# A change to a kernel

A Trainium2 kernel in raw Bass. Each change is traced through the code before it is run; then its result is given, and at the end why.

## The inputs

The reference program's inputs, by name, type and shape:

~~~text
x: float32 [2048, 64]
adj: int32 [2048, 2048]
L0_gnn_W: float32 [64, 64]
L0_gnn_a: float32 [128, 1]
L1_gnn_W: float32 [64, 64]
L1_gnn_a: float32 [128, 1]
L2_gnn_W: float32 [2, 64, 64]
L2_gnn_lin_w: float32 [2, 128, 32]
L2_gnn_lin_b: float32 [2, 32]
L2_gnn_attn: float32 [2, 32, 1]
L2_gnn_mlp_w: float32 [192, 64]
L2_gnn_mlp_b: float32 [64]
L3_gnn_w_k: float32 [64, 8]
L3_gnn_w_q: float32 [64, 8]
~~~

## The kernel

This version passes the check below. Parts that the changes do not touch are left out, as marked.

~~~python
import math
from contextlib import ExitStack
import concourse.bass as bass
from concourse import mybir
P = 128
N = 2048
F = 64
NB = N // P
CH = 1024
NCH = N // CH
CB = CH // P
HB = CB // 2
BANK = 512
U = 4
GAT = 4
# ... lines 16 to 18 left out
WIN = 32
# ... lines 20 to 22 left out
SPAN = WIN * EXPS * 128 * (1 - 2.0 ** -12)
SLOPE = 0.2
FIX = GAT
REACH = 8.1
LEAN = 5.5 * 128
PARTS = 3
KR = PARTS * PARTS * EMB
# ... lines 30 to 32 left out
for _name, _width in (("ident", P), ("center", P), ("pick", 2), ("wt", GAT * 2 * (F + 2)),
                      ("half", 2), ("win", WIN), ("wTt", GAT * P), ("av", GAT * 2), ("lwT", 2 * P), ("atv", 2),
# ... lines 35 to 41 left out
def program(nc, xT_d, cst_d, late_d, adjT_d, out_d):
# ... lines 43 to 46 left out
    with ctx:
        def sb(name, shape, dt=f32):
            return ctx.enter_context(nc.sbuf_tensor(name, shape, dt))
        def ps(name, shape):
            return ctx.enter_context(nc.psum_tensor(name, shape, f32))
        def sem(name):
            return ctx.enter_context(nc.semaphore(name))
# ... lines 54 to 61 left out
        aB = sb("aB", [P, N])
        KQ = wB[:].bitcast(bf16).rearrange("p (c t n) -> p c t n", c=NCH, t=2)
        accf = aB
        row3 = sb("row3", [PARTS, CH], bf16)
# ... lines 66 to 73 left out
        ident, center, pick = const("ident"), const("center"), const("pick")
        wt = const("wt").rearrange("p (l k) -> p l k", l=GAT)
        wt4 = const("wt").rearrange("p (l h f) -> p l h f", l=GAT, h=2)
        half = const("half")
        mw = const("mw").rearrange("p (t f) -> p t f", t=3)
        wkq, mb, win = const("wkq"), const("mb"), const("win")
        restore = const("restore")
        wTt = const("wTt")[0:F].rearrange("p (l k) -> p l k", l=GAT)
        av = const("av")[0:F].rearrange("p (l t) -> p l t", l=GAT)
        lwT = const("lwT")[0:32].rearrange("p (l k) -> p l k", l=2)
        atv, lbv = const("atv")[0:32], const("lbv")[0:32]
# ... lines 85 to 90 stand in the diff
        mhalf = sb("mhalf", [P, CB])
        lnS = sb("lnS", [P, 1])
        cb = sb("cb", [P, 2])
        x = sb("x", [P, NCH, BANK])
        xq = sb("xq", [P, NCH, BANK])
        hq = sb("hq", [P, NCH, BANK])
        g = sb("g", [P, NCH, BANK])
        h0 = sb("h0", [P, NCH, BANK])
        h1 = sb("h1", [P, NCH, BANK])
        sS = sb("sS", [P, BANK])
        pS = big[:, 5 * N:5 * N + CH].bitcast(f32)
# ... lines 102 to 107 left out
        sq = sb("sq", [P, NCH, BANK])
        Wh = [sb(f"Wh{k}", [P, NB, F]) for k in range(2)]
        level = sb("level", [P, NB, WIN], bf16)
        gridz = sb("gridz", [P, NB, WIN])
        code = gridz[:].rearrange("p b w -> p (b w)")
        uv = [sb(f"uv{k}", [P, NB, 2]) for k in range(2)]
        v8 = [sb(f"v8{k}", [P, NB]) for k in range(2)]
        v2 = [sb(f"v2{k}", [P, NB]) for k in range(2)]
        vext = sb("vext", [P, 2])
        rowx = sb("rowx", [2, 1])
        diag2 = sb("diag2", [2, 2])
        rng = sb("rng", [P, 4])
        wsq = sb("wsq", [F, FIX])
        normsq = sb("normsq", [P, FIX])
        norm = sb("norm", [P, FIX])
        bound = sb("bound", [P, FIX])
        step = sb("step", [P, FIX])
# ... lines 125 to 130 stand in the diff
        rr = sb("rr", [P, NB])
        ff = sb("ff", [P, NB])
        ffk = sb("ffk", [P, NB])
        wS = sb("wS", [P, CB])
        r1 = sb("r1", [P, CB])
        r2 = sb("r2", [P, CB])
        w3 = sb("w3", [P, NB, PARTS], bf16)
        kq = sb("kq", [P, CB, 2, EMB])
        kqr = sb("kqr", [P, CB, 2, EMB])
        parts = sb("parts", [P, CB, 2, PARTS, EMB], bf16)
        Kst = sb("Kst", [P, CB, KPAD], bf16)
# ... lines 142 to 149 left out
        X = [ps(f"X{k}", [P, CH]) for k in range(2)]
        PROD = [ps(f"PROD{k}", [P, BANK]) for k in range(2)]
        S = ps("S", [P, BANK])
        M = ps("M", [P, BANK])
# ... lines 154 to 163 left out
        consts = sem("consts")
# ... lines 165 to 181 left out
        wrow_ready = sem("wrow_ready")
        wB_psum = sem("wB_psum")
        wB_ready = sem("wB_ready")
# ... lines 185 to 190 left out
        level_ready = sem("level_ready")
        nv_param = sem("nv_param")
        wsquare_ready = sem("wsquare_ready")
        reachsq_ready = sem("reachsq_ready")
        reach_ready = sem("reach_ready")
        wsq_ready = sem("wsq_ready")
        norm_psum = sem("norm_psum")
        normsq_ready = sem("normsq_ready")
        norm_ready = sem("norm_ready")
        top_psum = sem("top_psum")
# ... lines 201 to 206 stand in the diff
        p_free = sem("p_free")
        p_added = sem("p_added")
        prod_done = sem("prod_done")
        s_copied = sem("s_copied")
        p_copied = sem("p_copied")
        sum_psum = sem("sum_psum")
        rec_ready = sem("rec_ready")
        rec_psum = sem("rec_psum")
        om_ready = sem("om_ready")
        t_ready = sem("t_ready")
# ... lines 217 to 244 left out
        q_psum = sem("q_psum")
        z_ready = sem("z_ready")
        zT_psum = sem("zT_psum")
        y_ready = sem("y_ready")
        out_ready = sem("out_ready")
        TURN = [(PROD[0], PROD[1]), (M, PROD[1])]
        LOWER = [(M, S), (M, PROD[1])]
        LAG = 5
        back = [X[0][:, BANK:CH], M[:]]
        ADD_BEHIND = ({3: (1,), 6: (4,), 8: (5,), 12: (10,)}, {3: (1,), 5: (2, 3), 7: (4,)})
# ... lines 255 to 261 stand in the diff
            return ((0, 1, 4, 5, 10), (0, 1, 2, 3, 4))[c_all % NCH]
        def first_sum(c_all):
            return next(k for k in range(1, NB, 2) if k not in added(c_all))
        def added_by(c_all, k):
            return ADDS * (c_all - 1) + max(added(c_all).index(k), 1)
        def kept(c, k):
            return att[c][:, (k + CB) % NB if c == 0 else k, :]
        def blocks(c, hh):
            return slice(CB * c + HB * hh, CB * c + HB * (hh + 1))
# ... lines 271 to 279 stand in the diff
            return (X[1][:, 0:BANK] if n % 2 == 0 else M, EB[n % 2])[hh]
        def slot(n):
            return stage[:, SLOT_OF[n], :] if SLOT_OF[n] < 8 else aB[:, CH:N].bitcast(i32)
        def uses(n):
            return sum(1 for m in range(n + 1) if SLOT_OF[m] == SLOT_OF[n])
        def by_dve(n):
            return n < NB and n % 3 == 0
        def copies_by_dve(n):
            return sum(1 for m in range(n + 1) if by_dve(m))
        def copies_by_act(n):
# ... lines 290 to 294 left out
        def feat(hh):
            return slice(F * hh, F * (hh + 1))
        def cols(c):
            return slice(c * CH, (c + 1) * CH)
        def half_cols(c, hh):
            return slice(c * CH + hh * BANK, c * CH + (hh + 1) * BANK)
# ... lines 301 to 308 left out
                        sp.wait_ge(adj8_dve, copies_by_dve(held[-1]))
                b = n % NB
                sp.dma_start(slot(n), adjT_d[b * P:(b + 1) * P, cols(n // NB)]).then_inc(ld_adj[SLOT_OF[n]], 16)
            sp.dma_start(late[:], late_d).then_inc(ld_late, 16)
            for c in range(NCH):
                sp.wait_ge(out_ready, c + 1)
                sp.dma_start(out_d[c], x[:, c, :]).then_inc(st_out, 16)
            sp.wait_ge(st_out, 16 * NCH)
        @block.gpsimd
        def _(pool):
# ... lines 319 to 324 stand in the diff
            pool.memset(Kst[:], 0.0).then_inc(consts, 1)
            pool.wait_ge(consts, N_C)
            n_root = [0]
            def inverse_root(dst, src):
                n_root[0] += 1
                pool.wait_ge(var_ready, n_root[0])
                pool.tensor_tensor(dst, src, mhalf[:], ALU.pow).then_inc(r_ready, 1)
            def below_one(c):
                pool.tensor_scalar(xq[:, c, :], x[:, c, :], -1.0, None, ALU.add).then_inc(xq_ready, 1)
            def mix_terms(c):
                pool.wait_ge(h0_ready, c + 1)
                pool.tensor_scalar(xq[:, c, :], h0[:, c, :], SLOPE, -(1 - SLOPE), ALU.mult, ALU.add).then_inc(xq_ready, 1)
# ... lines 337 to 341 left out
            pool.tensor_tensor(norm[:], normsq[:], mhalf[:, 0:FIX], ALU.pow).then_inc(norm_ready, 1)
# ... lines 343 to 358 left out
        def _(act):
            act.dma_start(cst[:], cst_d).then_inc(ld_c, 16)
            act.wait_ge(consts, N_C)
            def square(n):
                act.wait_ge(d_psum, n + 1)
                act.activation(sq[:, n % 2, :], centred(n)[:], ACT.Square).then_inc(sq_ready, 1)
            def w_row(n):
                act.wait_ge(wrow_psum, n + 1)
                act.activation(row3[:], EB[n % 2][:].bitcast(bf16)[0:PARTS, :], ACT.Copy).then_inc(wrow_ready, 1)
            def w_broadcast(n):
                c = n % 2
                act.wait_ge(wB_psum, n + 1)
                for hh in range(2):
                    act.activation(wB[:, half_cols(c, hh)], row_bank(n, hh)[:], ACT.Copy).then_inc(wB_ready, 1)
# ... lines 373 to 381 stand in the diff
                if t >= U:
                    act.wait_ge(p_free, (t - U) // 2 + 1)
                    if (t - U) % NB in added((t - U) // NB):
                        act.wait_ge(p_added, added_by((t - U) // NB, (t - U) % NB))
                    if (t - U) % NB >= NB - 2:
                        act.wait_ge(prod_done, (t - U) // NB + 1)
                act.activation(prob[:, t % U, :], X[t % 2][:], ACT.Exp, bias=v2[l % 2][:, k:k + 1]).then_inc(p_ready, 1)
            def sum_copy(l, c):
                act.wait_ge(p_free, (NCH * l + c + 1) * NB // 2)
                act.activation(sS[:], S[:], ACT.Copy).then_inc(s_copied, 1)
                act.wait_ge(prod_done, NCH * l + c + 1)
                act.activation(pS, PROD[c][:], ACT.Copy).then_inc(p_copied, 1)
            def elu_exp(l, c):
# ... lines 395 to 398 left out
                elif 5 <= n <= 6:
                    act.wait_ge(h_ready, n - 4)
                elif n == 7:
# ... lines 402 to 404 left out
                else:
                    ins = act.activation(eo, om, ACT.Exp, bias=lnS[:, 0:1])
# ... lines 407 to 422 left out
            def adjacency8(n):
                b, part = n % NB, cols(n // NB)
                act.wait_ge(adj_ready, n + 1)
                act.activation(adj[:, b, part], nadj[:, b, part], ACT.Identity, bias=1.0,
# ... lines 427 to 429 left out
            w_row(0)
            w_broadcast(0)
            adjacency8(4)
            adjacency8(5)
            w_row(1)
            w_broadcast(1)
            for n in range(7, NB):
                if not by_dve(n):
                    adjacency8(n)
            for l in range(GAT):
# ... lines 440 to 446 stand in the diff
                if l:
                    w_row(2 * l + 1)
                for k in range(NB):
                    exponential(l, 0, k)
                    if l == 0 and k % 2 and k < 12:
                        adjacency8(NB + 3 + k)
                        adjacency8(NB + 4 + k)
                    if l == 0 and k == 13:
# ... lines 455 to 460 stand in the diff
                    exponential(l, 1, k)
                    if k == 1:
                        sum_copy(l, 0)
                    if k == 6:
                        elu_exp(l, 0)
                    if k == 11 and l < 2:
                        square(2 * l + 2)
                    if k == 11 and l == 3:
                        square(2 * GAT - 2)
                    if k == 13 and l == 3:
# ... lines 471 to 479 left out
            def stored(c, k):
                s = NB * c + k
                act.wait_ge(s_ready, s + 1)
                act.activation(kept(c, k), X[s % 2][:], ACT.Copy).then_inc(s_stored, 1)
            def lower_row(c):
                act.wait_ge(low_psum, c + 1)
                for b in range(2):
                    act.activation(accf[:, half_cols(c, b)], LOWER[c][b][:], ACT.Copy).then_inc(low_ready, 1)
# ... lines 488 to 495 left out
            def reciprocal_copy(c):
                act.wait_ge(rowrec_psum, c + 1)
                act.activation(recB[c], (M, X[0])[c][:, 0:BANK], ACT.Copy).then_inc(recB_ready, 1)
# ... lines 499 to 505 left out
            square(2 * GAT - 1)
# ... lines 507 to 536 left out
        def _(pe):
            pe.wait_ge(consts, N_C)
# ... lines 539 to 547 left out
            for l in range(GAT):
# ... lines 549 to 552 left out
            def repeat(bank_of, count):
                for _ in range(count):
                    pe.matmul(bank_of[:, 0:BANK], bigI[:], nadj[:, 0, 0:BANK], start=True, stop=True)
            def centre(n):
# ... lines 557 to 559 left out
                elif n % 2 == 0:
# ... lines 561 to 593 left out
            def w_rows(n):
                c = n % 2
                pe.wait_ge(w3_ready, n + 1)
                for b in range(CB):
                    last = pe.transpose(EB[c][:].bitcast(bf16)[0:PARTS, b * P:(b + 1) * P], w3[:, CB * c + b, :], identb[:])
                last.then_inc(wrow_psum, 1)
            def w_broadcast(n):
                c = n % 2
                pe.wait_ge(wrow_ready, n + 1)
                for hh in range(2):
                    last = pe.matmul(row_bank(n, hh)[:], ones3[:], row3[:, hh * BANK:(hh + 1) * BANK], start=True, stop=True)
# ... lines 605 to 610 stand in the diff
                    last = pe.matmul(EB[c][feat(hh), bb * P:(bb + 1) * P], col, ident, start=True, stop=True)
                last.then_inc(rb_psum, 1)
            def reach_row():
                pe.wait_ge(vext_ready, 1)
                pe.wait_ge(p_copied, 5)
                pe.transpose(PROD[0][0:2, 0:P], vext[:], ident).then_inc(vrow_psum, 1)
            def reach_spread():
                pe.wait_ge(diag_ready, 1)
                pe.matmul(PROD[0][:, 0:2], onef2[:], diag2[:], start=True, stop=True).then_inc(range_psum, 1)
            def early_levels(l, lo, hi):
                pe.wait_ge(level_ready, 2 * l)
                pe.wait_ge(wh_ready, 2 * (2 * l + 1))
                for jb in range(lo, hi):
                    for q in range(4):
                        pe.matmul(M[WIN * q:WIN * (q + 1), :], level[:, jb, :],
                                  adj[:, jb, q * BANK:(q + 1) * BANK], start=jb == 0, stop=False)
            def top_levels(l):
                pe.wait_ge(level_ready, 2 * l + 1)
                pe.wait_ge(wB_ready, 2 * (2 * l + 1))
                for jb in range(CB if l else 0, NB):
                    if l == 0:
                        chunk_levels(0, jb)
                        continue
                    for q in range(4):
                        last = pe.matmul(M[WIN * q:WIN * (q + 1), :], level[:, jb, :],
                                         adj[:, jb, q * BANK:(q + 1) * BANK], start=jb == 0, stop=jb == NB - 1)
                if l:
                    last.then_inc(top_psum, 1)
                if l == 2:
                    root_broadcast(0)
                elif l:
                    repeat(X[0], 4)
# ... lines 643 to 649 stand in the diff
                else:
                    pe.wait_ge(adj8_act, copies_by_act(NB * c + jb))
                for q in range(2 * c, 2 * c + 2):
                    last = pe.matmul(M[WIN * q:WIN * (q + 1), :], level[:, jb, :],
# ... lines 654 to 663 stand in the diff
            def mask(l, c, k):
                t = NB * (NCH * l + c) + k
                pe.wait_ge(x_written, t + 1)
                for hh in range(2):
                    for side in range(2):
                        last = pe.matmul(X[t % 2][feat(side), hh * BANK:(hh + 1) * BANK], bigI[:, feat(side)],
                                         nadj[:, k, half_cols(c, hh)], start=False, stop=True, skip_group_check=True)
                last.then_inc(x_masked, 1)
            def products(l, c, k):
                t = NB * (NCH * l + c) + k
                pe.wait_ge(p_ready, t + 1)
                for hh in range(2):
                    last = pe.matmul(PROD[c][feat(hh), :], Wh[l % 2][:, k, :], prob[:, t % U, hh * BANK:(hh + 1) * BANK],
# ... lines 677 to 681 left out
            def sums(l, c, k):
# ... lines 683 to 690 left out
                for strip in range(4):
                    tile, hh = t - 1 + strip // 2, strip % 2
                    src = acc[c] if tile == t - 1 and k - 1 in added(c_all) else prob[:, tile % U, :]
                    last = pe.matmul(S[32 * strip:32 * strip + 32, :], onesf[:, 0:32],
                                     src[:, hh * BANK:(hh + 1) * BANK], start=k == first_sum(c_all),
# ... lines 696 to 751 left out
            pe.matmul(X[1][:, 0:FIX], onesf[0:F, 0:1].broadcast_to([F, P]), wsq[:], start=True,
                      stop=True).then_inc(norm_psum, 1)
            for n in range(NCH):
                features(n)
            for n in range(NCH):
                w_rows(n)
                w_broadcast(n)
            for l in range(GAT):
                top_levels(l)
                if l:
                    w_rows(2 * l + 1)
                repeat(M, 17 if l else 8)
# ... lines 764 to 770 stand in the diff
                    for p in range(NB // 2):
                        k = 2 * p
                        if p == 0 and l == 2:
                            pe.wait_ge(h0_ready, c + 1)
                        if c and p == NB // 2 - 1:
                            pe.wait_ge(p_ready, NB * (NCH * l + c + 1))
                            sums(l, c, k + 1)
                            products(l, c, k)
                            total(l, 1)
                            products(l, c, k + 1)
                            continue
                        if l == 0 and c == 0:
                            products(0, 0, k)
                            products(0, 0, k + 1)
                            if p == 6:
                                shift_products(0, 2, 4)
# ... lines 787 to 793 left out
                                mask(0, 1, 0)
                                mask(0, 1, 1)
                            continue
                        for i in range(2):
                            products(l, c, k + i)
                            if p < NB // 2 - 1:
                                mask(l, c, k + 2 + i)
                            else:
                                mask(l, 1, i)
                        sums(l, c, k + 1)
# ... lines 804 to 810 stand in the diff
                            total(l, 0)
                        if p == 1:
                            reciprocal_rows(l, 0)
                        if l < 2:
                            if p == 4:
                                centre(2 * l + 2)
                            if p == 5:
                                variances(2 * l + 2)
                        if l < 3:
                            if p == 2 and l == 2:
# ... lines 821 to 837 left out
                if l == 3:
                    repeat(X[0], 2)
# ... lines 840 to 842 left out
                if l < 2:
# ... lines 844 to 851 left out
                    repeat(X[0], 2)
                if l == 2:
# ... lines 854 to 857 left out
                    repeat(X[0], 4)
            def score(s):
# ... lines 860 to 862 left out
                for hh in range(2):
                    pe.matmul(X[s % 2][:, hh * BANK:(hh + 1) * BANK], bigI[:], nadj[:, jb, half_cols(c, hh)],
                              start=True, stop=False)
                for hh in range(2):
                    last = pe.matmul(X[s % 2][:, hh * BANK:(hh + 1) * BANK],
                                     KQ[0:KPAD, jb // CB, 1, (jb % CB) * P:(jb % CB + 1) * P],
                                     KQ[0:KPAD, c, 0, hh * BANK:(hh + 1) * BANK], start=False, stop=True)
# ... lines 870 to 882 left out
            def propagate(out, c, src, jb):
                for hh in range(2):
                    last = pe.matmul(out[feat(hh), :], src[:, jb, :], kept(c, jb)[:, hh * BANK:(hh + 1) * BANK],
# ... lines 886 to 892 left out
            def row_totals(c):
                pe.wait_ge(rowsum_ready, c + 1)
                for bb in range(HB):
                    last = pe.matmul((M, X[0])[c][:, 2 * bb:2 * bb + 2], sT[:, bb * P:(bb + 1) * P],
                                     ident[:, F - 1::F], start=True, stop=True)
                last.then_inc(rowsum_psum, 1)
            def spread_totals(c):
                pe.wait_ge(rowrec_ready, c + 1)
                for b in range(CB):
                    hh, bb = b % 2, b // 2
                    col = rec8[:, b:b + 1].broadcast_to([P, F])
                    last = pe.matmul((M, X[0])[c][feat(hh), bb * P:(bb + 1) * P], col, ident, start=True, stop=True)
                last.then_inc(rowrec_psum, 1)
            def turn(n):
# ... lines 907 to 909 left out
                for bb in range(HB):
                    rows = z[n % 2][:, bb * P:(bb + 1) * P]
                    if n < NCH:
                        last = pe.matmul(back[n % 2][:, bb * P:(bb + 1) * P], rows, restore, start=True, stop=True)
                    else:
                        last = pe.transpose(back[n % 2][:, bb * P:(bb + 1) * P], rows, ident)
# ... lines 916 to 965 left out
            for q in range(1, 4):
                for c in range(NCH):
                    n = NCH * q + c
                    for jb in range(NB):
# ... lines 970 to 977 left out
                        last = propagate(PROD[c] if q % 2 == 0 else X[1][:, c * BANK:(c + 1) * BANK], c, Y[(q + 1) % 2], jb)
# ... lines 979 to 989 left out
        def _(dve):
            steps = [0]
            def link(ins):
                steps[0] += 1
                ins.then_inc(dve_step, 1)
                dve.wait_ge(dve_step, steps[0])
# ... lines 996 to 1000 left out
            def split(src, dst):
                link(dve.tensor_copy(dst[0], src))
                link(dve.tensor_tensor(r1[:], src, dst[0], ALU.subtract))
                link(dve.tensor_copy(dst[1], r1[:]))
                link(dve.tensor_tensor(r2[:], r1[:], dst[1], ALU.subtract))
# ... lines 1006 to 1009 left out
            def variance(n):
                c = n % 2
                dve.wait_ge(var_psum, n + 1)
                dve.tensor_scalar(var[:, CB * c:CB * (c + 1)].rearrange("p (h b) -> p h b", h=2),
                                  sums_of(n)[:, 300:300 + CB].rearrange("p (b h) -> p h b", h=2), 1.0 / F, 1e-5,
                                  ALU.mult, ALU.add).then_inc(var_ready, 1)
# ... lines 1016 to 1019 left out
            def features(n):
# ... lines 1021 to 1025 left out
                for i in range(2):
                    raw = feature_block(n, i)[:, :, :, F:F + 2]
                    if lf < 3:
                        scale = quarter(rr, c, i).unsqueeze(3).broadcast_to([P, 2, 2, 2])
                        link(dve.tensor_tensor(dst[:, :, i, :, :], raw, scale, ALU.mult))
                    else:
                        link(dve.tensor_copy(dst[:, :, i, :, :], raw))
            def feature_rows(n, i):
# ... lines 1034 to 1036 left out
                if lf < 3:
                    scale = quarter(rr, c, i).unsqueeze(3).broadcast_to([P, 2, 2, F])
                    ins = dve.tensor_tensor(dst, raw, scale, ALU.mult)
# ... lines 1040 to 1042 left out
            def row_parts(n):
                lf, c = n // 2, n % 2
                u = uv[lf % 2][:, CB * c:CB * (c + 1), 0]
                if lf < 2:
                    link(dve.tensor_scalar(wS[:], u, -(1 - SLOPE), None, ALU.mult))
                else:
                    link(dve.tensor_scalar(wS[:], u, cb[:, lf - 2:lf - 1], -(1 - SLOPE), ALU.add, ALU.mult))
                signal(split(wS[:], [w3[:, CB * c:CB * (c + 1), k] for k in range(PARTS)]), w3_ready, n + 1)
            def value_levels(l):
# ... lines 1052 to 1054 left out
                dve.tensor_scalar(v8[par][:], v, 1 - SLOPE, None, ALU.mult)
                dve.tensor_scalar(v2[par][:], v, SLOPE, None, ALU.mult)
            def block_levels(l, lo, hi):
                v = uv[l % 2][:, lo:hi, 1]
                link(dve.scalar_tensor_tensor(gridz[:, lo:hi, :], v.unsqueeze(2).broadcast_to([P, hi - lo, WIN]),
                                              istep[:, l:l + 1], win.unsqueeze(1).broadcast_to([P, hi - lo, WIN]),
                                              ALU.mult, ALU.add))
                dve.tensor_scalar(level[:, lo:hi, :].bitcast(i16), gridz[:, lo:hi, :], 0.0, float(TOP), ALU.max,
                                  ALU.min).then_inc(level_ready, 1)
            def reach_maximum():
                dve.wait_ge(wsquare_ready, 1)
                link(dve.tensor_reduce(rowsq[:], g[:].rearrange("p c (b f) -> p (c b) f", f=F), AX.X, ALU.add))
                dve.tensor_reduce(vext[:, 0:1], rowsq[:], AX.X, ALU.max)
                dve.tensor_reduce(vext[:, 1:2], rowsq[:], AX.X, ALU.max).then_inc(vext_ready, 1)
            def reach_diagonal():
                dve.wait_ge(vrow_psum, 1)
                link(dve.tensor_reduce(rowx[:], PROD[0][0:2, 0:P], AX.X, ALU.max))
                dve.tensor_scalar(diag2[:], ident[0:2, 0:2], rowx[:], None, ALU.mult).then_inc(diag_ready, 1)
            def reach_square():
                dve.wait_ge(range_psum, 1)
                dve.tensor_scalar(rng[:, 0:1], PROD[0][:, 0:1], 1e-30, None, ALU.max).then_inc(reachsq_ready, 1)
            def reach_bound():
                dve.wait_ge(reach_ready, 1)
                link(dve.tensor_tensor(reach[:], reach[:], rng[:, 0:1], ALU.mult))
                link(dve.tensor_scalar(reach[:], reach[:], (1 - SLOPE) * 1.001 / REACH, SLOPE, ALU.mult, ALU.add))
                link(dve.tensor_scalar(bound[:, 3:4], bound[:, 3:4], reach[:], None, ALU.mult))
                link(dve.tensor_scalar(step[:, 3:4], bound[:, 3:4], 2.0 / SPAN, None, ALU.mult))
                link(dve.reciprocal(istep[:, 3:4], step[:, 3:4]))
# ... lines 1083 to 1088 stand in the diff
                dve.tensor_tensor(wsq[:], dst, dst, ALU.mult).then_inc(wsq_ready, 1)
            def weight_norms():
                dve.wait_ge(norm_psum, 1)
                dve.tensor_scalar(normsq[:], X[1][:, 0:FIX], 1e-30, None, ALU.max).then_inc(normsq_ready, 1)
            def value_bounds():
                dve.wait_ge(norm_ready, 1)
                link(dve.tensor_tensor(bound[:], norm[:], normsq[:], ALU.mult))
                link(dve.tensor_scalar(bound[:], bound[:], REACH, None, ALU.mult))
                link(dve.tensor_scalar(step[:], bound[:], 2.0 / SPAN, None, ALU.mult))
                link(dve.reciprocal(istep[:], step[:]))
# ... lines 1099 to 1104 stand in the diff
                                  ALU.min).then_inc(code_ready, 1)
            def low_rows(l, c, hh):
# ... lines 1107 to 1124 stand in the diff
                c_all = NCH * l + c
                t = NB * c_all + k
                dve.wait_ge(p_ready, t + 1)
                if k == 1:
                    ins = dve.tensor_tensor(acc[c], prob[:, (t - 1) % U, :], prob[:, t % U, :], ALU.add)
                else:
                    dve.wait_ge(p_added, added_by(c_all, k) - 1)
                    ins = dve.tensor_tensor(acc[c], acc[c], prob[:, t % U, :], ALU.add)
                ins.then_inc(p_added, 1)
            def reciprocals(l, c):
                n = NCH * l + c
                dve.wait_ge(sum_psum, n + 1)
                dve.reciprocal(rec8[:], EA[c][:, 0:CB]).then_inc(rec_ready, 1)
            def falling(l, c):
# ... lines 1139 to 1141 left out
                dve.scalar_tensor_tensor(om, pS, 0.0, EA[c][:], ALU.min, ALU.mult).then_inc(om_ready, 1)
            def rising(l, c):
                dve.wait_ge(rec_psum, NCH * l + c + 1)
                dve.wait_ge(p_copied, NCH * l + c + 1)
                signal(dve.scalar_tensor_tensor(rp, pS, 0.0, EA[c][:], ALU.max, ALU.mult), rp_ready, NCH * l + c + 1)
            def shifted(l, c):
                n = NCH * l + c
                s = 1.0 if l < 2 else 1 - SLOPE
                dve.wait_ge(xq_ready, min(n, 4 + c) + 1)
                signal(dve.scalar_tensor_tensor(tb, rp, s, xq[:, c, :], ALU.mult, ALU.add), t_ready, n + 1)
            def activated(l, c):
                n = NCH * l + c
                dve.wait_ge(e_ready, n + 1)
                ins = dve.tensor_tensor((x, x, h1)[l][:, c, :], tb, eo, ALU.add)
                if l < 2:
                    signal(ins, x_new, n + 1)
                else:
                    signal(ins, h_ready, n - 3)
            def input_rows(c):
                dve.wait_ge(rb_psum, c + 1)
                signal(dve.tensor_tensor(h0[:, c, :], g[:, c, :], EB[c][:], ALU.mult), h0_ready, c + 1)
            def mlp_rows(c):
                dve.wait_ge(ld_late, 16)
                dve.wait_ge(mlp_psum, c + 1)
                ins = dve.scalar_tensor_tensor(x[:, c, :], EB[c][:], mb, x[:, c, :], ALU.add, ALU.add)
                signal(ins, x_new, 2 * 2 + c + 1)
            def norms(c):
                dve.wait_ge(kq_psum, c + 1)
                dve.wait_ge(r_ready, 7 + 2 * c)
                b = slice(CB * c, CB * (c + 1))
                link(dve.tensor_tensor(var[:, b].rearrange("p (h b) -> p h b", h=2),
                                       EB[c][:, 0:CB].rearrange("p (b h) -> p h b", h=2),
                                       rr[:, b].rearrange("p (h b) -> p h b", h=2), ALU.mult))
                link(dve.tensor_tensor(var[:, b], var[:, b], rr[:, b], ALU.mult))
                dve.tensor_scalar(var[:, b], var[:, b], 1e-24, None, ALU.max).then_inc(var_ready, 1)
            def keys_scaled(c):
                dve.wait_ge(r_ready, 8 + 2 * c)
                b = slice(CB * c, CB * (c + 1))
                link(dve.tensor_tensor(ff[:, b], ff[:, b], rr[:, b], ALU.mult))
                link(dve.tensor_scalar(ffk[:, b], ff[:, b], 1.0 / math.sqrt(EMB), None, ALU.mult))
# ... lines 1182 to 1185 left out
                dve.tensor_tensor(new[:, :, :, 0, :], raw[:, :, :, 0:EMB], spread(ffk), ALU.mult)
                link(dve.tensor_tensor(new[:, :, :, 1, :], raw[:, :, :, EMB:], spread(ff), ALU.mult))
            def keys_split(c):
                link(dve.tensor_copy(parts[:, :, :, 0, :], kq[:]))
                link(dve.tensor_tensor(kqr[:], kq[:], parts[:, :, :, 0, :], ALU.subtract))
                link(dve.tensor_copy(parts[:, :, :, 1, :], kqr[:]))
                link(dve.tensor_tensor(kqr[:], kqr[:], parts[:, :, :, 1, :], ALU.subtract))
                link(dve.tensor_copy(parts[:, :, :, 2, :], kqr[:]))
                if c:
                    dve.wait_ge(kT_psum, c)
                Ks = Kst[:, :, 0:KR].rearrange("p n (a r) -> p n a r", a=PARTS)
                Qs = Qst[:, :, 0:KR].rearrange("p n (a b e) -> p n a b e", a=PARTS, b=PARTS)
                for t in range(PARTS):
# ... lines 1199 to 1201 left out
            def first_rows(c):
                dve.wait_ge(y0_psum, c + 1)
                b = slice(CB * c, CB * (c + 1))
# ... lines 1205 to 1208 left out
                dve.tensor_tensor(new, old, scale, ALU.mult).then_inc(y0_ready, 1)
            dve.wait_ge(consts, N_C)
            dve.wait_ge(ld_c, 16)
            dve.tensor_copy(identb[:], ident).then_inc(dve_const, 1)
            dve.tensor_scalar(bigI[:], ident, BIG, None, ALU.mult).then_inc(dve_const, 1)
# ... lines 1214 to 1217 left out
            for hh in range(2):
                dve.tensor_copy(wt4[feat(hh), :, hh, F:F + 2],
                                M[feat(hh), 16:16 + 2 * GAT].rearrange("p (l t) -> p l t", l=GAT)).then_inc(prep_ready, 1)
            weight_squares()
            dve.memset(Qst[:], 0.0).then_inc(dve_const, 1)
            def mask_words(n):
                dve.wait_ge(ld_adj[SLOT_OF[n]], 16 * uses(n))
                dve.tensor_scalar(nadj[:, n % NB, cols(n // NB)], slot(n), 0, -1.0, ALU.is_gt, ALU.add).then_inc(adj_ready, 1)
# ... lines 1226 to 1250 left out
            for l in range(GAT):
# ... lines 1252 to 1256 left out
                    for i in range(2):
                        feature_rows(2 * l + 1, i)
                    if l < 3:
                        shifted(l - 1, 1)
                if l == 0:
                    for n in range(NB - 1, NB + 2):
                        mask_words(n)
                top_codes(l + 2 if l else 1, slice(0, P if l else P // 2))
                if l == 0:
                    for n in range(NB + 2, NB + 4):
# ... lines 1267 to 1279 stand in the diff
                        if k <= 10:
                            for n in range(NB + (5 if k > 1 else 4) + k, NB + 6 + (k if k else -1)):
                                mask_words(n)
                        if k == 13:
                            top_codes(2, slice(P // 2, P))
                        if k == NB - 1:
                            for hh in range(2):
                                target_first(0, 1, hh)
                                target_second(0, 1, hh)
# ... lines 1289 to 1298 stand in the diff
                    exponents(l, 1, k)
                    for i in ADD_BEHIND[1].get(k, ()):
                        accumulate(l, 1, i)
                    if k == 4:
                        reciprocals(l, 0)
                    if k == 5:
                        falling(l, 0)
                    if k == 6:
                        rising(l, 0)
                    if l == 2:
                        if k == 1:
                            reach_maximum()
                        if k == 8:
                            reach_diagonal()
                        if k == 11:
                            reach_square()
                        if k == 14:
# ... lines 1316 to 1321 stand in the diff
                    if l < 2:
                        if k == 13:
                            clip(2 * l + 2)
                        if k == 15:
                            variance(2 * l + 2)
                    if l == 3:
                        if k == 11:
                            mlp_rows(0)
                        if k == 13:
                            clip(6)
# ... lines 1332 to 1349 left out
                if l == 2:
                    activated(l, 1)
# ... lines 1352 to 1356 left out
            def maxima(c, k):
                s = NB * c + k
                dve.wait_ge(s_stored, s + 1)
                if k:
                    ins = dve.tensor_tensor(accf[:, cols(c)], accf[:, cols(c)], kept(c, k), ALU.max)
# ... lines 1362 to 1364 left out
            def column_max(c):
                dve.wait_ge(maxT_psum, c + 1)
                for b in range(2):
                    ins = dve.tensor_reduce(vm[:, HB * b:HB * (b + 1)], TURN[c][b][:].rearrange("p (b n) -> p b n", b=HB),
                                            AX.X, ALU.max)
                link(ins)
                signal(dve.tensor_scalar(vm[:], vm[:], -1.0, None, ALU.mult), vm_ready, c + 1)
            def lowered(c, k):
                dve.wait_ge(low_ready, 2 * (c + 1))
                dve.tensor_tensor(kept(c, k), kept(c, k), accf[:, cols(c)], ALU.add).then_inc(s_lowered, 1)
            def row_reciprocals(c):
# ... lines 1376 to 1378 left out
                dve.reciprocal(rec8[:], (M, X[0])[c][:, 0:CB]).then_inc(rowrec_ready, 1)
            def scaled(n):
# ... lines 1381 to 1387 left out
                src = PROD[c][:] if q % 2 == 0 else X[1][:, c * BANK:(c + 1) * BANK]
                ins = dve.tensor_tensor(z[n % 2], src, recB[c], ALU.mult)
                signal(ins, z_ready, n + 1)
                if q % 2:
                    coef = (0.5, 1.0 / 6.0)[q // 2]
                    ins = dve.scalar_tensor_tensor(x[:, c, :], z[n % 2], coef, x[:, c, :], ALU.mult, ALU.add)
                    if q == 3:
                        ins.then_inc(out_ready, 1)
                    else:
                        link(ins)
            def restored(c):
                dve.wait_ge(restored_psum, c + 1)
                signal(dve.tensor_tensor(x[:, c, :], x[:, c, :], S[:], ALU.add), x_restored, c + 1)
# ... lines 1401 to 1424 left out
            for k in range(NB):
# ... lines 1426 to 1428 left out
                if k == 12:
                    scaled(0)
            restored(0)
            row_reciprocals(1)
            for n in range(1, 4 * NCH):
                scaled(n)
                if n == 1:
                    restored(1)
def kernel(**inputs):
# ... lines 1438 to 1444 left out
    def put(name, value, rows=slice(None)):
        to, table = (late, LATE) if name in LATE else (cst, CONST)
        at, width = table[name]
        to[rows, at:at + width] = value
# ... lines 1449 to 1454 left out
    for hh in range(2):
        rows = slice(F * hh, F * (hh + 1))
        wide = np.zeros((F, GAT, 2, F + 2), dtype=np.float32)
        wide[:, :, hh, 0:F] = w.transpose(1, 0, 2)
        put("wt", wide.reshape(F, -1), rows)
        both = np.zeros((F, 3, 2, F), dtype=np.float32)
        both[:, :, hh, :] = a["L2_gnn_mlp_w"].reshape(3, F, F).transpose(1, 0, 2)
        put("mw", both.reshape(F, -1), rows)
        pair = np.zeros((F, 2, 2 * EMB), dtype=np.float32)
        pair[:, hh, :] = np.concatenate([a["L3_gnn_w_k"], a["L3_gnn_w_q"]], axis=1)
        put("wkq", pair.reshape(F, -1), rows)
        put("half", np.arange(2) == hh, rows)
        put("mb", a["L2_gnn_mlp_b"].reshape(F, 1), rows)
    restore = np.eye(P)
    for hh in range(2):
# ... lines 1470 to 1472 left out
    put("win", LOW + SPAN / 2 - np.arange(WIN) * (EXPS * 128))
    wT = w.transpose(2, 0, 1)
    put("wTt", np.concatenate([wT, wT], axis=2).reshape(F, -1), slice(0, F))
    av = np.zeros((F, GAT, 2), dtype=np.float32)
    for l, name in enumerate(("L0_gnn_a", "L1_gnn_a")):
        av[:, l, :] = a[name].reshape(2, F).T
    put("av", av.reshape(F, -1), slice(0, F))
    put("lwT", a["L2_gnn_lin_w"].transpose(2, 0, 1).reshape(32, -1), slice(0, 32))
    put("atv", a["L2_gnn_attn"][:, :, 0].T, slice(0, 32))
    put("lbv", a["L2_gnn_lin_b"].T, slice(0, 32))
    arrays = {
        "xT": a["x"].reshape(NCH, 2, BANK, F).transpose(0, 1, 3, 2).reshape(NCH, P, BANK),
# ... lines 1485 to 1492 left out
    out = nc.dram_tensor("out", (NCH, P, BANK), mybir.dt.float32, kind="ExternalOutput").ap()
# ... lines 1494 to 1496 left out
    return outT.reshape(NCH, 2, F, BANK).transpose(0, 1, 3, 2).reshape(N, F)
~~~

## The check

Each version is built for the chip and then run in the instruction-level simulator with its race detector on. The run must end, and the outputs must be finite and agree with the reference within bounds. A version can fail by a data race, a semaphore race, a deadlock, NaN or inf, wrong values, a read of memory that it has not written, or a refusal by the build. The simulator fills memory that was never written with NaN and refuses most reads of bytes that still belong to an earlier tile.

## Change 1, to the kernel above

~~~diff
--- before.py
+++ after.py
@@ -85,6 +85,9 @@
         identb = sb("identb", [P, P], bf16)
         bigI = sb("bigI", [P, P], bf16)
         ones3 = sb("ones3", [PARTS, P], bf16)
+        minus3 = sb("minus3", [PARTS, P], bf16)
+        cFull = sb("cFull", [P, P])
+        cLow = sb("cLow", [P, P])
         onesf = sb("onesf", [P, F])
         onef2 = sb("onef2", [2, P])
         c16 = sb("c16", [P, P])
@@ -125,6 +128,7 @@
         istep = sb("istep", [P, FIX])
         nvs = sb("nvs", [P, GAT])
         nvb = sb("nvb", [P, GAT])
+        nvb2 = sb("nvb2", [P, GAT])
         rowsq = sb("rowsq", [P, NB])
         reach = sb("reach", [P, 1])
         var = sb("var", [P, NB])
@@ -201,6 +205,10 @@
         code_ready = sem("code_ready")
         nv_psum = sem("nv_psum")
         nv_ready = sem("nv_ready")
+        c_scaled = sem("c_scaled")
+        first_psum = sem("first_psum")
+        first_minus = sem("first_minus")
+        first_low = sem("first_low")
         x_written = sem("x_written")
         x_masked = sem("x_masked")
         p_ready = sem("p_ready")
@@ -255,7 +263,7 @@
         ADDS = 4
         SLOT_OF = [n % SLOTS for n in range(NB)] + [(7, 8, 4, 5, 6)[j % 5] for j in range(NB)]
         block = ctx.enter_context(nc.Block())
-        N_C = 7
+        N_C = 8
         def added(c_all):
             if c_all == 0:
                 return ()
@@ -271,9 +279,11 @@
         def bank(c, hh):
             return (EA, EB)[hh][c]
         def shift_bank(l, q):
-            if l == 0 and q >= 2:
+            if q >= 2:
                 return (PROD[1], M)[q - 2][:]
-            return X[q // 2][:, (q % 2) * BANK:(q % 2 + 1) * BANK]
+            return X[0][:, q * BANK:(q + 1) * BANK]
+        def shift_count(l, q):
+            return q + 1 if l == 0 else 2 * l + q + 1
         def row_bank(n, hh):
             if n < NCH:
                 return bank(n % 2, hh)
@@ -319,6 +329,7 @@
             pool.memset(onesf[:], 1.0).then_inc(consts, 1)
             pool.memset(mhalf[:], -0.5).then_inc(consts, 1)
             pool.memset(ones3[:], 1.0).then_inc(consts, 1)
+            pool.memset(minus3[:], -1.0).then_inc(consts, 1)
             pool.memset(onef2[:], 1.0).then_inc(consts, 1)
             pool.memset(c16[:], 2.0 ** -16).then_inc(consts, 1)
             pool.memset(lnS[:], math.log(1 - SLOPE)).then_inc(consts, 1)
@@ -373,9 +384,14 @@
             def shift_rows(l, lo, hi):
                 act.wait_ge(nv_param, 1 + l // 3)
                 for q in range(lo, hi):
-                    act.wait_ge(nv_psum, 4 * l + q + 1)
+                    act.wait_ge(nv_psum, shift_count(l, q))
                     act.activation(aB[:, q * BANK:(q + 1) * BANK], shift_bank(l, q),
                                    ACT.Identity, bias=nvb[:, l:l + 1], scale=nvs[:, l:l + 1]).then_inc(nv_ready, 1)
+            def first_low_rows(l):
+                for hh in range(2):
+                    act.wait_ge(first_psum, 4 * (l - 1) + hh + 1)
+                    act.activation(aB[:, half_cols(0, hh)], X[1][:, hh * BANK:(hh + 1) * BANK], ACT.Identity,
+                                   bias=nvb2[:, l:l + 1]).then_inc(first_low, 1)
             def exponential(l, c, k):
                 t = NB * (NCH * l + c) + k
                 act.wait_ge(x_masked, t + 1)
@@ -440,7 +456,10 @@
                 if l == 0:
                     adjacency8(NB)
                     adjacency8(NB + 1)
-                shift_rows(l, 0, 4 if l else 2)
+                if l:
+                    first_low_rows(l)
+                else:
+                    shift_rows(0, 0, 2)
                 if l == 0:
                     adjacency8(NB + 2)
                     adjacency8(NB + 3)
@@ -455,6 +474,8 @@
                         shift_rows(0, 2, 4)
                     if k == 3 and l:
                         w_broadcast(2 * l + 1)
+                    if k == 5 and l:
+                        shift_rows(l, 2, 4)
                     if k == 14 and l == 2:
                         feature_squares()
                 for k in range(NB):
@@ -605,6 +626,8 @@
                 last.then_inc(wB_psum, 1)
             def root_broadcast(c):
                 pe.wait_ge(wB_ready, 2 * (4 + c + 1))
+                if c:
+                    pe.wait_ge(nv_ready, shift_count(2, 2))
                 for b in range(CB):
                     hh, bb = b // HB, b % HB
                     col = rr[:, CB * c + b:CB * c + b + 1].broadcast_to([P, F])
@@ -643,7 +666,10 @@
                 else:
                     for hh in range(2):
                         repeat(X[1][:, hh * BANK:(hh + 1) * BANK], 1)
-                shift_products(l, 0, 4 if l else 2)
+                if l:
+                    first_targets(l)
+                else:
+                    shift_products(0, 0, 2)
             def chunk_levels(c, jb):
                 if by_dve(NB * c + jb):
                     pe.wait_ge(adj8_dve, copies_by_dve(NB * c + jb))
@@ -654,10 +680,24 @@
                                      adj[:, jb, q * BANK:(q + 1) * BANK], start=jb == 0, stop=jb == NB - 1)
                 if jb == NB - 1:
                     last.then_inc(top_psum, 1)
+            def first_targets(l):
+                pe.wait_ge(wrow_ready, 2 * l + 1)
+                for hh in range(2):
+                    last = pe.matmul(X[1][:, hh * BANK:(hh + 1) * BANK], minus3[:], row3[:, hh * BANK:(hh + 1) * BANK],
+                                     start=True, stop=False)
+                last.then_inc(first_minus, 1)
+                pe.wait_ge(first_minus, l)
+                pe.wait_ge(c_scaled, l)
+                pe.wait_ge(code_ready, l + 2)
+                for t, scaled in ((1, cLow), (0, cFull)):
+                    for hh in range(2):
+                        rows = slice(WIN * hh, WIN * (hh + 1))
+                        pe.matmul(X[t][:, hh * BANK:(hh + 1) * BANK], scaled[rows, :], code[rows, :],
+                                  start=t == 0, stop=True).then_inc(first_psum, 1)
             def shift_products(l, lo, hi):
                 pe.wait_ge(code_ready, l + 2 if l or lo else 1)
                 if lo:
-                    pe.wait_ge(wB_ready, 4)
+                    pe.wait_ge(wB_ready, 4 * (l + 1))
                 for q in range(lo, hi):
                     rows = slice(WIN * q, WIN * (q + 1))
                     pe.matmul(shift_bank(l, q), c16[rows, :], code[rows, :], start=True, stop=True).then_inc(nv_psum, 1)
@@ -764,7 +804,8 @@
                 if l == 0:
                     chunk_levels(1, 0)
                     chunk_levels(1, 1)
-                pe.wait_ge(nv_ready, 4 * (l + 1) if l else 2)
+                if l == 0:
+                    pe.wait_ge(nv_ready, 2)
                 mask(l, 0, 0)
                 mask(l, 0, 1)
                 for c in range(NCH):
@@ -804,7 +845,9 @@
                         if c == 0:
                             if p == 0 and l:
                                 w_broadcast(2 * l + 1)
-                            if p == 2 and l == 2:
+                            if p == 2:
+                                shift_products(l, 2, 4)
+                            if p == 3 and l == 2:
                                 root_broadcast(1)
                             continue
                         if p == 0:
@@ -1083,6 +1126,14 @@
                 dve.tensor_scalar(nvs[:, 3:4], step[:, 3:4], -1.0, None, ALU.mult)
                 signal(dve.scalar_tensor_tensor(nvb[:, 3:4], step[:, 3:4], float(LOW * WIN + LEAN), bound[:, 3:4],
                                                 ALU.mult, ALU.add), nv_param, 2)
+                offset_parts(slice(3, 4))
+            def offset_parts(part):
+                link(dve.tensor_scalar(nvb2[:, part], nvb[:, part], SLOPE, None, ALU.mult))
+            def scaled_ones(l):
+                if l > 1:
+                    dve.wait_ge(first_psum, 4 * (l - 1))
+                dve.tensor_scalar(cFull[:], c16[:], nvs[:, l:l + 1], None, ALU.mult)
+                dve.tensor_scalar(cLow[:], c16[:], nvs[:, l:l + 1], SLOPE, ALU.mult, ALU.mult).then_inc(c_scaled, 1)
             def weight_squares():
                 dve.wait_ge(prep_ready, 3)
                 dst = wt4[0:F, 0:FIX, 0, F + 1:F + 2].rearrange("p l t -> p (l t)")
@@ -1099,6 +1150,7 @@
                 dve.tensor_scalar(nvs[:, 0:FIX], step[:], -1.0, None, ALU.mult)
                 signal(dve.scalar_tensor_tensor(nvb[:, 0:FIX], step[:], float(LOW * WIN + LEAN), bound[:], ALU.mult,
                                                 ALU.add), nv_param, 1)
+                offset_parts(slice(0, FIX))
             def top_codes(n, rows):
                 dve.wait_ge(top_psum, n)
                 dve.tensor_scalar(code[rows, :], M[rows, :].bitcast(i32), float(LOW * 2 ** 16), float(TOP * 2 ** 16), ALU.max,
@@ -1107,18 +1159,24 @@
                 return sq[:, hh, :] if l == 0 and c == 0 else tbuf[:, hh * BANK:(hh + 1) * BANK]
             def target_first(l, c, hh):
                 b = half_cols(c, hh)
-                dve.wait_ge(nv_ready, 4 * l + 2 * c + hh + 1)
+                dve.wait_ge(nv_ready, shift_count(l, 2 * c + hh))
                 dve.wait_ge(wB_ready, 2 * (2 * l + c) + hh + 1)
                 link(dve.scalar_tensor_tensor(low_rows(l, c, hh), aB[:, b], SLOPE, wB[:, b], ALU.mult, ALU.subtract))
             def target_second(l, c, hh):
                 b = half_cols(c, hh)
                 link(dve.tensor_tensor(aB[:, b], aB[:, b], low_rows(l, c, hh), ALU.min))
+            def first_rows_of(l, hh):
+                b = half_cols(0, hh)
+                dve.wait_ge(first_psum, 4 * (l - 1) + 2 + hh + 1)
+                dve.wait_ge(first_low, 2 * (l - 1) + hh + 1)
+                link(dve.scalar_tensor_tensor(aB[:, b], X[0][:, hh * BANK:(hh + 1) * BANK], nvb[:, l:l + 1], aB[:, b],
+                                              ALU.add, ALU.min))
             def exponents(l, c, k):
                 t = NB * (NCH * l + c) + k
+                if k == 0 and c == 0 and l:
+                    dve.wait_ge(wB_ready, 4 * l + 2)
                 if k >= 2 or c:
                     dve.wait_ge(p_ready, t - 1)
-                elif k == 1:
-                    dve.wait_ge(nv_ready, 4 * (l + 1) if l else 2)
                 dve.scalar_tensor_tensor(X[t % 2][:], wB[:, cols(c)], v8[l % 2][:, k:k + 1], aB[:, cols(c)], ALU.max,
                                          ALU.add).then_inc(x_written, 1)
             def accumulate(l, c, k):
@@ -1267,13 +1325,14 @@
                         mask_words(n)
                 if l == 2:
                     input_rows(0)
-                if l == 1:
-                    activated(l - 1, 1)
                 if l:
                     row_parts(2 * l + 1)
                 for hh in range(2):
-                    target_first(l, 0, hh)
-                    target_second(l, 0, hh)
+                    if l:
+                        first_rows_of(l, hh)
+                    else:
+                        target_first(l, 0, hh)
+                        target_second(l, 0, hh)
                 for k in range(NB):
                     exponents(l, 0, k)
                     if l == 0:
@@ -1289,10 +1348,10 @@
                         continue
                     for i in ADD_BEHIND[0].get(k, ()):
                         accumulate(l, 0, i)
-                    if k in (5, 9, 11, 13):
+                    if k in (7, 9, 11, 13):
                         (target_second if k in (9, 13) else target_first)(l, 1, k // 10)
-                    if k == 1 and l == 2:
-                        activated(1, 1)
+                    if k == 1 and l in (1, 2):
+                        activated(l - 1, 1)
                     if k == 11 and l == 2:
                         input_rows(1)
                 for k in range(NB):
@@ -1316,6 +1375,8 @@
                             reach_bound()
                     if k == 7:
                         shifted(l, 0)
+                    if l < 3 and k == 15:
+                        scaled_ones(l + 1)
                     if l < 3:
                         if k == 8:
                             activated(l, 0)
~~~

### Trace

1. The hunks in order.
 - SBUF: `minus3` [3,128] bf16, `cFull` and `cLow` [128,128], `nvb2`.
 - Semaphores: `c_scaled`, `first_psum`, `first_minus`, `first_low`. `N_C` goes from 7 to 8.
 - `shift_bank`: q 2,3 go to PROD[1], M in every layer. `shift_count` is new.
 - Pool: memset of `minus3`.
 - ACT: `first_low_rows` (X[1] to aB chunk 0), and `shift_rows(l,2,4)` at k 5.
 - PE: `root_broadcast(1)` waits on `nv_ready` and moves to p 3; `first_targets` writes X[1], X[0]; `shift_products` at p 2; `nv_ready` wait kept for l=0 only.
 - DVE: `offset_parts`, `scaled_ones`, `first_rows_of`; the k==1 wait removed, a wB wait added; `activated(0,1)` moved to k 1; `target_first` moved from k 5 to 7.

2. Does `consts` reach 8? Pool memsets onesf, mhalf, ones3, minus3, onef2, c16, lnS, then Kst: eight increments. Closed. PE waits for it before reading `minus3`.

3. Do the `nv_psum` counts match? Layer 0 gives 4 increments. Layers 1, 2, 3 give 2 each, so the totals are 6, 8, 10. `shift_count(1,2)`=5, (1,3)=6, (3,3)=10. ACT increments `nv_ready` at the same rate. They match.

4. Is the algebra kept? Old: a = nvs·s + nvb, then min(a, SLOPE·a − w). New X[1] = −w + SLOPE·nvs·s, and ACT adds `nvb2` = SLOPE·nvb. X[0] = nvs·s, and DVE does (X[0] + nvb) min aB. `row3` holds the three bf16 parts of w, and −1 is exact in bf16, so the value is the same up to fp32 rounding.

5. Does the X[1] accumulation survive? `minus3` runs with `start=True, stop=False`; `cLow` has `start=t == 0`, which is False for t=1. Each half is a separate bank, so the two opening matmuls do not clear each other's bits. Half 1 uses rows 32:64, a different row tile from the three-row matmul, into the same bank. The Trainium skill's PSUM page warns that different row tiles must not write one bank together; `pe.wait_ge(first_minus, l)` separates them. Matmuls complete in program order, so an increment on the last one covers both. The four scaled matmuls go to four different banks.

6. Who writes the new operands before PE reads? `scaled_ones(l+1)` runs at k 15 of chunk 1 for l 0, 1, 2, so `c_scaled` is 1, 2, 3 when `first_targets(1..3)` wait. nvs column 3 is written in `reach_bound` at l=2, k=14, before the link on nvb2, then `scaled_ones(3)` at k 15. Overwriting: `first_psum` ≥ 4(l−1) covers all reads by the former layer. For l=2 that is 4, already given during layer 1, so no cycle.
 `nvb2` is linked before `c_scaled`; ACT reads it behind `first_psum`, which follows `c_scaled`.

7. Is `row3` still row 2l? PE waits `wrow_ready` 2l+1. ACT overwrites it in `w_row(2l+1)` after `wrow_psum`, which PE gives in `w_rows`, issued after `top_levels`. The reads come first.

8. Bank collisions in the first targets. ACT reads X[1] half 0 after count 4(l−1)+1 while PE writes half 1 or X[0]; DVE reads X[0] half 0 after +3 while PE writes half 1. Distinct banks always. `first_rows_of` has one PSUM tensor, one SBUF tensor and a pointer scalar: legal for VectorE.

9. Does removing the k==1 wait expose X[1]? For l≥1 DVE has passed `first_low` 2(l−1)+2 before `exponents(l,0,1)`, so ACT has finished with X[1]. For l=0, q 2,3 do not use X[1], and X[0] was covered by `target_first`. Masks use `start=False`; the X banks carry set bits from the full-width matmuls, so they add. PE mask order now rests on `x_written`, which DVE gives after those waits.
 wB chunk 0: the added wait `4 * l + 2` equals 2(2l+1), all broadcasts through n=2l. Good.

10. `shift_products(l,2,4)` at p 2: are PROD[1] and M free? `w_broadcast(2l+1)` wrote M and EB[1]; the wait `4 * (l + 1)` equals 2·(2l+2), both copies done. ACT copies them at k 3. Old PROD[1] sums of layer l−1 go out through `sum_copy(l-1,1)`; its call is in a left-out tail, but `rising(l-1,1)` reads that pS, and `activated` follows, so the copy falls in the layer changeover, ahead of k 3 on ACT.
 `code` lives in gridz; the DVE target waits on `nv_ready` at k 7 and 11 come after PE has read it and before the next layer's levels.

11. Does p 2 deadlock? PE has issued masks 6 and 7 and needs only p_ready of k 5. ACT does exponentials 0..5, then waits `nv_psum`; PE supplies it after the k 3 broadcast. DVE at k 7 has issued exponents 7, needing p_ready only through k 5, then waits `nv_ready`. Exponentials 6 and 7 need masks already issued. No cycle.
 PROD[1] is next written by `products(l,1,0)`, behind p_ready from ACT, after `shift_rows` in ACT's FIFO.

12. `root_broadcast(1)` at l=2, p 3: it waits `nv_ready` 7, PROD[1] read by ACT at k 5; PE has already passed products 6 and 7 there. `input_rows(1)` at DVE k 11 still follows. EB's allocation is left out; this wait would cover it being PROD[1], and `h0_ready` c+1 guards the products.

13. Chunk-1 targets: k 7 and 11 call `target_first` with k//10 = 0, 1; 9 and 13 call `target_second` with 0, 1. Pairs stay correct, before `exponents(l,1,0)`. aB chunk 1 is rewritten by ACT after `code_ready`, which followed the old layer's exponents.

14. Moving `activated(0,1)` to layer 1, k 1: could something earlier wait for `x_new` 2? `feature_rows(3)` and `shifted(0,1)` precede it on DVE in both versions, so layer 1's features do not need it. `shifted(1,0)` needs `xq_ready` 3 only in chunk 1. The chunk-0 targets no longer write tbuf; whether tb shares bytes with it cannot be read. The waits inside the left-out `elu_exp` cannot be read; its chunk-0 call is at chunk 1, k 6, later than this.

15. Space: 256 + 512 + 512 + 16 bytes per partition, small; the total cannot be formed. Four more semaphores.

16. No fault found. The riskiest new access is PE's write of M and PROD[1] in mid-chunk; `pe.wait_ge(wB_ready, 4 * (l + 1))` closes it. The remaining risk lies in left-out aliases and tails. A pass is forecast.

Verdict before the run: it passes the check (chance of passing: 86 in 100).

### Result

The version passed the check.

## Why change 1 passed

A near version failed with a data race:

~~~text
PsumBankConflict: PSUM bank conflict (core 0): PE WRITE(X1) and the earlier PE WRITE(X1) both use PSUM bank 3, partitions 0-31, and nothing orders them: the earlier instruction is PE instruction #501 and engine PE is only synchronized with PE instructions through #495. PSUM collision: two Tensor Engine matmuls from different row tiles (stationary operands at SBUF partitions 0 and 32, tiling mode 32x128) write the same PSUM bank quadrant (partitions 0-127 and 0-127) without ordering. The PE array runs different row tiles of one tiling mode concurrently; on trn2 this is NRT error 1004 (PSUM_COLLISION) at 4 or more fp32 columns per matmul and silently wrong sums at 1-2 columns.
[cut]
~~~

From that version to this one:

~~~diff
--- before.py
+++ after.py
@@ -208,4 +208,5 @@
         c_scaled = sem("c_scaled")
         first_psum = sem("first_psum")
+        first_minus = sem("first_minus")
         first_low = sem("first_low")
         x_written = sem("x_written")
@@ -683,6 +684,8 @@
                 pe.wait_ge(wrow_ready, 2 * l + 1)
                 for hh in range(2):
-                    pe.matmul(X[1][:, hh * BANK:(hh + 1) * BANK], minus3[:], row3[:, hh * BANK:(hh + 1) * BANK],
-                              start=True, stop=False)
+                    last = pe.matmul(X[1][:, hh * BANK:(hh + 1) * BANK], minus3[:], row3[:, hh * BANK:(hh + 1) * BANK],
+                                     start=True, stop=False)
+                last.then_inc(first_minus, 1)
+                pe.wait_ge(first_minus, l)
                 pe.wait_ge(c_scaled, l)
                 pe.wait_ge(code_ready, l + 2)
@@ -1346,5 +1349,5 @@
                     for i in ADD_BEHIND[0].get(k, ()):
                         accumulate(l, 0, i)
-                    if k in (5, 9, 11, 13):
+                    if k in (7, 9, 11, 13):
                         (target_second if k in (9, 13) else target_first)(l, 1, k // 10)
                     if k == 1 and l in (1, 2):
~~~

The easiest place to break is `X[1]` half 1 in `first_targets`. It is opened by `minus3[:]` against `row3`, whose stationary operand starts at partition 0. It is then accumulated onto by `scaled[rows, :]` with hh = 1, whose rows are 32:64. These are two row tiles writing the same PSUM bank.

The PSUM page of the Trainium skill says that different row tiles may not access one bank at the same time and that software must order them. Being on one PE queue is therefore not enough.

This version puts `last.then_inc(first_minus, 1)` on the second opening matmul and `pe.wait_ge(first_minus, l)` before the scaled ones. One increment per layer makes the count l.

The near version has neither line. Its message names two writes to X1 in bank 3 from partitions 0 and 32, in tiling mode 32x128, with PE synchronized only through #495. The earlier one, #501, is likely the half-1 `minus3` matmul. Half 0 uses rows 0:32, the same row tile, which fits bank 3 being the one reported.

The message equates the fault on trn2 with error 1004 or wrong sums, and the page's row-tile measurement agrees. A chip run of either version is not run.

The trace in hindsight. The forecast was right. Step 5 decided it: it named half 1, rows 32:64 and the `first_minus` wait, the exact pair behind the near version's message. Recounted: `consts` reaches 8, `nv_psum` ends layers 0 to 3 at 4, 6, 8 and 10, and `shift_count(2, 2)` is 7. Step 11 is false in one place: in layer 2 `PROD[1]` is not next written by `products(l,1,0)`. X, PROD, S and M fill all eight banks, and `row_bank` pairs M with EB[1] while X, PROD[0] and S are in use, so EB[1] can only be PROD[1] and `root_broadcast(1)` writes it at p 3. Its wait for `nv_ready` 7, read in step 12, orders that write.

Step 16 ranks the write of M and PROD[1] as riskiest, whereas the run of the near version points at step 5's place. Step 10 rests on the left-out tail for `sum_copy(l-1,1)`, step 12 guesses at EB's allocation, and step 14 leans on the left-out part of `elu_exp` and on how tb and tbuf are placed. The pass shows no fault there in the simulator but does not reveal those lines.

To carry over. When matmuls with few contraction rows, in one tiling mode, accumulate into one PSUM bank and quadrant from stationary operands starting in different 32-partition groups, check for a wait or an explicit drain between them, because PE program order does not separate row tiles of one tiling mode.
